# A change to a kernel

A Trainium2 kernel in raw Bass. Each change is traced through the code before it is run; then its result is given, and at the end why.

## The inputs

From the reference program:

~~~python
kernel_name = 'mk_recurrent_d1_jaxref_r8_a4db24'
_drawn_inputs = setup_inputs
def setup_inputs(seed: int=0):
    np.random.seed(seed)
    _w = jnp.asarray
    def _L0_attn_setup():
        import jax, jax.numpy as jnp
        import numpy as np
        MAX_WAVELENGTH = 10000.0
        NEG_INF = -1000000000.0
        def apply_rope(x):
            S, D = (x.shape[1], x.shape[-1])
            inv_freq = 1.0 / MAX_WAVELENGTH ** (jnp.arange(0, D, 2, dtype=jnp.float32) / D)
            t = jnp.arange(S, dtype=jnp.float32)[:, None] * inv_freq[None, :]
            emb = jnp.concatenate([t, t], axis=-1)
            cos = jnp.cos(emb)[None, :, None, :].astype(x.dtype)
            sin = jnp.sin(emb)[None, :, None, :].astype(x.dtype)
            x1, x2 = jnp.split(x, 2, axis=-1)
            rotated = jnp.concatenate([-x2, x1], axis=-1)
            return x * cos + rotated * sin
        key = jax.random.key(seed)
        k1, k2, k3 = jax.random.split(key, 3)
        B, S, dim = (2, 256, 128)
        x = jax.random.normal(k1, (B, S, dim), dtype=jnp.float32)
        w_qkv = jax.random.normal(k2, (dim, 3 * dim), dtype=jnp.float32) * dim ** (-0.5)
        w_proj = jax.random.normal(k3, (dim, dim), dtype=jnp.float32) * dim ** (-0.5)
        b_proj = jnp.zeros((dim,), dtype=jnp.float32)
        return {'x': x, 'w_qkv': w_qkv, 'w_proj': w_proj, 'b_proj': b_proj}
    _L0_attn_in = _L0_attn_setup()
    def _L0_ffn_setup():
        import jax, jax.numpy as jnp
        import numpy as np
        DIM = 128
        HIDDEN = 384
        SCALE = 1.0 / 127.0
        def _dequant(w_int, dtype):
            return w_int.astype(dtype) * jnp.asarray(SCALE, dtype)
        key = jax.random.key(seed)
        k_x, k_g, k_u, k_d = jax.random.split(key, 4)
        x = jax.random.normal(k_x, (4, 256, DIM), dtype=jnp.float32)
        w_gate = jax.random.randint(k_g, (HIDDEN, DIM), -127, 128, dtype=jnp.int32)
        w_up = jax.random.randint(k_u, (HIDDEN, DIM), -127, 128, dtype=jnp.int32)
        w_down = jax.random.randint(k_d, (DIM, HIDDEN), -127, 128, dtype=jnp.int32)
        return {'x': x, 'w_gate': w_gate, 'w_up': w_up, 'w_down': w_down}
    _L0_ffn_in = _L0_ffn_setup()
    _d = {'L0_attn_x': _L0_attn_in['x'], 'L0_attn_w_qkv': _L0_attn_in['w_qkv'], 'L0_attn_w_proj': _L0_attn_in['w_proj'], 'L0_attn_b_proj': _L0_attn_in['b_proj'], 'L0_ffn_w_gate': _L0_ffn_in['w_gate'], 'L0_ffn_w_up': _L0_ffn_in['w_up'], 'L0_ffn_w_down': _L0_ffn_in['w_down']}
    _x0 = _d['L0_attn_x']
    _d['L0_attn_x'] = jax.random.normal(jax.random.fold_in(jax.random.key(seed), 1), (8, 512, 128), dtype=_x0.dtype)
    del _x0
    return _d
def setup_inputs(seed=0):
    import zlib
    import numpy as np
    out = dict(_drawn_inputs(seed))
    spreads = {'L0_attn_b_proj': (0.0, 0.1)}
    factors = {}
    for name, (base, spread) in spreads.items():
        noise = np.random.default_rng([zlib.crc32(name.encode()), seed]).standard_normal(out[name].shape)
        drawn = base * np.exp(spread * noise) if base else spread * noise
        out[name] = jnp.asarray(drawn.astype(out[name].dtype))
    for name, factor in factors.items():
        out[name] = (out[name] * factor).astype(out[name].dtype)
    return out
~~~

## The kernel

This version passes the check below. Parts that the changes do not touch are left out, as marked.

~~~python
import concourse.bass as bass
from concourse import mybir
from contextlib import ExitStack
B, S, D = 8, 512, 128
H, DH = 16, 8
HID = 384
P = 128
TB = S // P
NT = B * TB
HC = HID // P
GH = 4
NG = H // GH
GROUPS = B * NG
NPROD = 6
ROWS = NPROD * DH
SHIFT_ROW = 96
PAIRS = ("hml", "hm", "h")
TILES = 10
RING = 3
M_BANK, O_BANK, X_BANK = 3, 6, 7
EPS = 1e-5
MASKED = -1.0e9
def wait(eng, sem, value):
    if isinstance(value, int) and value <= 0:
        return
    eng.wait_ge(sem, value)
def wait_apart(eng, sem, value, met, met_value):
    if not isinstance(value, int):
        value = eng.to_reg(value)
    eng.wait_ge(met, met_value)
    wait(eng, sem, value)
def exists(b, g):
    return not isinstance(b, int) or 0 <= NG * b + g < GROUPS
def attn_ffn_block(nc, x, w_qkv, w_proj, b_proj, w_gate, w_up, w_down,
                   cos_t, sin_t, ident_f, ident_h, mask_h, scratch, out):
    fp32 = mybir.dt.float32
    bf16 = mybir.dt.bfloat16
    i32 = mybir.dt.int32
    ALU = mybir.AluOpType
    ACT = mybir.ActivationFunctionType
    AX = mybir.AxisListType
    SCALE = float(DH) ** -0.5
# ... lines 43 to 45 left out
    with ctx:
        def sb(name, shape, dt=fp32):
            return ctx.enter_context(nc.sbuf_tensor(name, shape, dt))
        def sem(name):
            return ctx.enter_context(nc.semaphore(name))
        cosT, sinT = sb("cosT", [P, S]), sb("sinT", [P, S])
        idf, idh = sb("idf", [P, P]), sb("idh", [P, P], bf16)
        maskh = sb("maskh", [P, P], bf16)
        wqkv, wqk = sb("wqkv", [P, 3 * D]), sb("wqk", [P, 2, D])
        wp, bias = sb("wp", [P, D]), sb("bias", [P, D])
        wgT, wuT, wdT = sb("wgT", [P, HC, P]), sb("wuT", [P, HC, P]), sb("wdT", [P, HC, P])
        x_all = sb("x_all", [P, NT, D])
        gate_all = sb("gate_all", [P, NT, D])
        v_all = sb("v_all", [P, NT, D])
        stats, t6 = sb("stats", [P, NT, 6]), sb("t6", [P, 5, NT])
        mean, rstd = sb("mean", [P, NT]), sb("rstd", [P, NT])
        xnT = sb("xnT", [P, S])
        thf = sb("thf", [P, S])
        ropc, rops, roped, rest = (sb("ropc", [P, 2, S]), sb("rops", [P, 2, S]),
                                   sb("roped", [P, 2, S]), sb("rest", [P, 2, S]))
        parts = sb("parts", [P, 2, 2, 3, S], bf16)
        QA, KA = sb("QA", [P, NG, GH, S], bf16), sb("KA", [P, NG, GH, S], bf16)
        PT = sb("PT", [P, 2, GH, 1280])
        Vb = sb("Vb", [P, TB, 2, GH, 2, 32])
        rmax, nmax = sb("rmax", [P, 2, GH, TB]), sb("nmax", [P, 3, GH * TB])
        msp, mT = sb("msp", [P, 8, GH * TB], bf16), sb("mT", [3 * GH * TB, 2, P], bf16)
        OS, rl, AN, AT = sb("OS", [P, S]), sb("rl", [P, TB, 8]), sb("AN", [P, TB, D]), sb("AT", [P, S])
        sS, fo = sb("sS", [P, TB, D]), sb("fo", [P, TB, D])
        pt_flat = PT[:, :, :, :].rearrange("p a h c -> p (a h c)")
        xn = pt_flat[:, 0:S].rearrange("p (t d) -> p t d", d=D)
# ... lines 76 to 80 left out
        bank = [ctx.enter_context(nc.psum_tensor(f"bank{i}", [P, S], fp32)) for i in range(8)]
        idf_in, consts_in, wi_in, x_in = sem("idf_in"), sem("consts_in"), sem("wi_in"), [sem(f"x_in{i}") for i in range(4)]
        dve_prep, pool_prep = sem("dve_prep"), sem("pool_prep")
# ... lines 84 to 86 left out
        gate_done, up_done, th_ready, up_copied, t1_ready, h_ready = (
            sem("gate_done"), sem("up_done"), sem("th_ready"), sem("up_copied"), sem("t1_ready"), sem("h_ready"))
        down_done, thf_ready, g_stored = sem("down_done"), sem("thf_ready"), sem("g_stored")
        q_done, k_done, v_done, v_stored = sem("q_done"), sem("k_done"), sem("v_done"), sem("v_stored")
        q_roped, k_roped, roped_ready = sem("q_roped"), sem("k_roped"), sem("roped_ready")
        hi_ready, rest_ready, mid_ready, lo_ready = (
            sem("hi_ready"), sem("rest_ready"), sem("mid_ready"), sem("lo_ready"))
        parts_written = sem("parts_written")
        aug_in = [sem(f"aug_in{i}") for i in range(NG)]
        shift_in = [sem("shift_in0"), sem("shift_in1")]
        e_done, exp_done, m_done, red_done = sem("e_done"), sem("exp_done"), sem("m_done"), sem("red_done")
        masked, pv_done, o_copied, vb_ready = sem("masked"), sem("pv_done"), sem("o_copied"), sem("vb_ready")
        shift_chain, msp_ready, mt_done, mt_copied = (
            sem("shift_chain"), sem("msp_ready"), sem("mt_done"), sem("mt_copied"))
        tr_done, rl_ready, norm_ready, ant_done, at_copied = (
# ... lines 102 to 105 left out
        def at_parity(t, b):
            return t[:, b % 2] if isinstance(b, int) else t[:, bass.ds(b % 2, 1)].rearrange("p o q a s -> p (o q) a s")
        def exp_blocks(k):
            if k < 4:
                return [(0, k, 0)]
            if k < 8:
                return [(0, k - 4, 1), (384, k - 4, 3)]
            return [(0, 2 * (k - 8), 2), (256, 2 * (k - 8) + 1, 2)]
        def max_blocks(k):
            pair, r = divmod(k, 5)
            if r < 2:
                return [(0, 2 * pair + r, 3)]
            if r < 4:
                return [(0, 2 * pair + r - 2, 2), (384, 2 * pair + r - 2, 0)]
            return [(0, 2 * pair, 1), (256, 2 * pair + 1, 1)]
        def freed(b, g, k):
            tile = TILES * (g % NG) + k
            return b * (TILES * NG) + TILES * g + k + (0 if tile == 0 else 1 - RING)
        def ring(g, k):
            return (TILES * (g % NG) + k) % RING
        KEY_COL = {0: 0, 1: 512, 3: 896, 2: 1024}
        def attention_steps(eng, step, tail=lambda: None):
            step(-1, 2)
            tail()
            step(-1, 3)
            for g in range(2 * NG):
                step(g // NG, g % NG)
            with eng.Fori(2, B - 1) as b:
                for g in range(NG):
                    step(b, g)
            for g in range(NG):
                step(B - 1, g)
            for g in range(3):
                step(B, g)
        @block.sync
        def _(sp):
            def load_x(i):
                sp.dma_start(x_all[:, 8 * i:8 * i + 8, :], x_v[:, 8 * i:8 * i + 8, :]).then_inc(x_in[i], 16)
            sp.dma_start(wi[:, 0, :, :], w_gate.rearrange("(c p) k -> p c k", p=P)).then_inc(wi_in, 16)
            sp.dma_start(wi[:, 1, :, :], w_up.rearrange("(c p) k -> p c k", p=P)).then_inc(wi_in, 16)
            sp.dma_start(wi[:, 2, :, :], w_down.rearrange("p (c k) -> p c k", c=HC)).then_inc(wi_in, 16)
            for i in range(4):
                load_x(i)
            def write_parts(b):
                wait_apart(sp, parts_written, b * 96, wi_in, 48)
                wait_apart(sp, lo_ready, b + 1, wi_in, 48)
                row = 0
                for n, names in enumerate(PAIRS):
                    m = len(names)
                    dst_q = scratch[b, 0, row:row + m * DH].rearrange("(a d) h t -> (d h) a t", a=m)
                    dst_k = scratch[b, 1, row:row + m * DH].rearrange("(a d) h t -> (d h) a t", a=m)
                    sp.dma_start(dst_q, at_parity(parts, b)[:, 0, 0:m, :]).then_inc(parts_written, 16)
                    sp.dma_start(dst_k, at_parity(parts, b)[:, 1, n:n + 1, :].broadcast_to([P, m, S])).then_inc(parts_written, 16)
                    row += m * DH
            def load_aug(b, g):
                if not exists(b, g):
                    return
                bb, slot = b + g // NG, g % NG
                first = (slot // 2) * 8 + slot % 2
                wait_apart(sp, e_done, b * (TILES * NG) + TILES * (g - NG + 1), wi_in, 48)
                for side, dst in ((0, QA), (1, KA)):
                    sp.dma_start(dst[0:ROWS, slot, :, :],
                                 scratch[bb, side, :, first:first + 7:2, :]).then_inc(aug_in[slot], 16)
            def step(b, g):
                if not isinstance(b, int) or b >= 0:
                    load_aug(b, g + 3)
                if exists(b, g + 1):
                    gn = g + 1
                    wait_apart(sp, mt_copied, b * NG + gn + 1, wi_in, 48)
                    wait_apart(sp, e_done, b * (TILES * NG) + TILES * (gn - NG + 1), wi_in, 48)
                    for part in range(3):
                        sp.dma_start(QA[SHIFT_ROW + part:SHIFT_ROW + part + 1, gn % NG, :, :]
                                     .rearrange("o h (i q) -> o (h i) q", q=P),
                                     mT[16 * part:16 * part + 16, gn % 2, :]).then_inc(shift_in[gn % 2], 16)
                if isinstance(b, int) and b == 0 and g == 0:
                    sp.wait_ge(parts_written, 96 * B)
                if g == 0 and (not isinstance(b, int) or b >= 2):
                    store(b - 2)
            def store(b):
                wait_apart(sp, f_ready, b + 1, wi_in, 48)
                sp.dma_start(out_v[:, bass.ds(b * TB, TB), :], fo[:, :, :]).then_inc(out_written, 16)
            write_parts(0)
            sp.wait_ge(parts_written, 96)
            sp.wait_ge(pool_prep, 7)
            for g in range(3):
                load_aug(0, g)
            with sp.Fori(1, B - 1) as b:
                write_parts(b)
            attention_steps(sp, step, lambda: write_parts(B - 1))
            store(B - 1)
            wait(sp, out_written, 16 * B)
        @block.gpsimd
        def _(pool):
            nc.gpsimd.memset(QA[:, :, :, :], 0.0).then_inc(pool_prep, 1)
            nc.gpsimd.memset(KA[:, :, :, :], 0.0).then_inc(pool_prep, 1)
            pool.wait_ge(pool_prep, 2)
            nc.gpsimd.memset(KA[SHIFT_ROW:SHIFT_ROW + 3, :, :, :], 1.0).then_inc(pool_prep, 1)
            pool.wait_ge(pool_prep, 3)
            nc.gpsimd.memset(Vb[:, :, :, :, :, :], 0.0).then_inc(pool_prep, 1)
            pool.wait_ge(pool_prep, 4)
            nc.gpsimd.memset(msp[:, 3:8, :], 0.0).then_inc(pool_prep, 1)
            for gl in range(2):
                nc.gpsimd.memset(Vb[:, :, :, :, gl, 16 * gl + DH:16 * gl + 2 * DH], 1.0).then_inc(pool_prep, 1)
            def hidden(b):
                for c in range(HC):
                    wait(pool, t1_ready, b * HC + c + 1)
                    wait(pool, up_copied, b * HC + c + 1)
                    if c == 0:
                        wait(pool, down_done, b)
                    nc.gpsimd.tensor_tensor(hT[:, c, :], t1[:, c, :], ups[:, c, :], ALU.mult).then_inc(h_ready, 1)
            def low_parts(b):
                wait(pool, mid_ready, b + 1)
                nc.gpsimd.tensor_tensor(at_parity(parts, b)[:, :, 2, :], rest[:, :, :],
                                        at_parity(parts, b)[:, :, 1, :],
                                        ALU.subtract).then_inc(lo_ready, 1)
# ... lines 221 to 223 left out
            with pool.Fori(2, B) as b:
                hidden(b)
                low_parts(b - 1)
            def tail():
                low_parts(B - 1)
            def shift_parts(b, g):
                wait_apart(pool, mt_done, b * NG + g, pool_prep, 7)
                wait_apart(pool, red_done, b * (TILES * NG) + TILES * (g + 1), pool_prep, 7)
                flat = rmax[:, g % 2, :, :].rearrange("p h i -> p (h i)")
                for stage in range(5):
                    if stage == 0:
                        ins = nc.gpsimd.tensor_scalar(nmax[:, 0, :], flat, -1.0, None, ALU.mult)
                    elif stage == 1:
                        ins = nc.gpsimd.tensor_copy(msp[:, 0, :], nmax[:, 0, :])
                    elif stage == 2:
                        ins = nc.gpsimd.tensor_tensor(nmax[:, 1, :], nmax[:, 0, :], msp[:, 0, :], ALU.subtract)
                    elif stage == 3:
                        ins = nc.gpsimd.tensor_copy(msp[:, 1, :], nmax[:, 1, :])
                    else:
                        ins = nc.gpsimd.tensor_tensor(msp[:, 2, :], nmax[:, 1, :], msp[:, 1, :], ALU.subtract)
                    if stage < 4:
                        ins.then_inc(shift_chain, 1)
                        wait_apart(pool, shift_chain, b * (4 * NG) + 4 * g + stage + 1, pool_prep, 7)
                    else:
                        ins.then_inc(msp_ready, 1)
            def step(b, g):
                if g % 2 == 0 and exists(b, g):
                    half = g // 2
                    wait(pool, pv_done, b * (4 * NG) + 4 * (g - 2))
                    wait(pool, v_stored, B)
                    wait(pool, pool_prep, 7)
                    for gl in range(2):
                        src = v_all[:, bass.ds(b * TB, TB), :].rearrange(
                            "p t (f c a d) -> p t f c a d", f=2, c=GH, a=2)[:, :, half, :, gl, :]
                        nc.gpsimd.tensor_copy(Vb[:, :, half, :, gl, 16 * gl:16 * gl + DH], src).then_inc(vb_ready, 1)
                if exists(b, g):
                    par = g % 2
                    for j, after in ((0, 4), (1, 8), (3, 8), (2, 10)):
                        wait_apart(pool, exp_done, b * (TILES * NG) + TILES * g + after, pool_prep, 7)
                        blk = PT[:, par, :, KEY_COL[j]:KEY_COL[j] + P]
                        nc.gpsimd.affine_select(out=blk, in_=blk, compare_op=ALU.is_ge, fill=0.0, base=0,
                                                pattern=[[0, GH], [1, P]],
                                                channel_multiplier=-1).then_inc(masked, 1)
                if exists(b, g + 2):
                    shift_parts(b, g + 2)
                if g == 3 and (not isinstance(b, int) or 1 <= b < B):
                    finish(b - 1)
            def finish(b):
                wait(pool, s_ready, b + 1)
                pool.wait_ge(g_stored, B)
                wait(pool, out_written, b * 16)
                nc.gpsimd.tensor_tensor(sS[:, :, :], sS[:, :, :], gate_all[:, bass.ds(b * TB, TB), :],
                                        ALU.mult).then_inc(sg_ready, 1)
                wait(pool, sg_ready, b + 1)
                nc.gpsimd.tensor_tensor(fo[:, :, :], sS[:, :, :], x_all[:, bass.ds(b * TB, TB), :],
                                        ALU.add).then_inc(f_ready, 1)
            attention_steps(pool, step, tail)
            finish(B - 1)
        @block.scalar
        def _(act):
            act.dma_start(idf[:, :], ident_f).then_inc(idf_in, 16)
            for dst, src in ((wqkv[:, :], w_qkv), (wp[:, :], w_proj),
                             (bias[:, :], b_proj.rearrange("(o d) -> o d", o=1).broadcast_to([P, D])),
                             (cosT[:, :], cos_t), (sinT[:, :], sin_t), (idh[:, :], ident_h),
                             (maskh[:, :], mask_h)):
                act.dma_start(dst, src).then_inc(consts_in, 16)
            act.wait_ge(var_ready, 1)
            first = rstd[:, 0:2 * TB]
            nc.scalar.activation(first, first, ACT.Sqrt).then_inc(std_ready, 1)
            for w, dst in enumerate((wgT, wuT, wdT)):
                act.wait_ge(wT_done, w + 1)
                nc.scalar.activation(dst[:, :, :].rearrange("p c k -> p (c k)"), bank[2 + w][:, 0:HID],
                                     ACT.Copy, scale=0.5 if w == 2 else 1.0).then_inc(wT_ready, 1)
            def normed(b):
                wait(act, tp_done, b + 1)
                wait(act, v_done, b)
                nc.scalar.activation(xnT[:, :], bank[0][:, :], ACT.Copy).then_inc(xnT_ready, 1)
            def outer_tanh(b):
                wait(act, down_done, b + 1)
                wait(act, g_stored, b)
                nc.scalar.activation(thf[:, :], bank[1][:, :], ACT.Tanh, scale=0.5).then_inc(thf_ready, 1)
            def chunk(b, c):
                wait(act, gate_done, b * HC + c + 1)
                wait(act, t1_ready, (b - 1) * HC + c + 1)
                nc.scalar.activation(th[:, c, :], bank[2 + 2 * c][:, :], ACT.Tanh, scale=0.5).then_inc(th_ready, 1)
                wait(act, up_done, b * HC + c + 1)
                wait(act, h_ready, (b - 1) * HC + c + 1)
                nc.scalar.activation(ups[:, c, :], bank[3 + 2 * c][:, :], ACT.Copy).then_inc(up_copied, 1)
            def high_parts(b):
                wait(act, roped_ready, b + 1)
                wait(act, parts_written, (b - 1) * 96)
                nc.scalar.activation(at_parity(parts, b)[:, :, 0, :], roped[:, :, :], ACT.Copy).then_inc(hi_ready, 1)
            def mid_parts(b):
                wait(act, rest_ready, b + 1)
                nc.scalar.activation(at_parity(parts, b)[:, :, 1, :], rest[:, :, :], ACT.Copy).then_inc(mid_ready, 1)
            def store_v(b):
                wait(act, v_done, b + 1)
                nc.scalar.activation(v_all[:, bass.ds(b * TB, TB), :].rearrange("p t d -> p (t d)"),
                                     bank[4][:, :], ACT.Copy).then_inc(v_stored, 1)
            def batch(b, first):
                normed(b)
                if first:
# ... lines 326 to 343 left out
            def tail():
                high_parts(B - 1)
                mid_parts(B - 1)
                outer_tanh(B - 1)
            def copy_shift(b, g):
                wait(act, mt_done, b * NG + g + 1)
                wait(act, shift_in[g % 2], b * 96 + 48 * ((g - 2) // 2 + 1))
                nc.scalar.activation(mT[:, g % 2, :], bank[X_BANK][0:3 * GH * TB, 0:P // 2].bitcast(bf16),
                                     ACT.Copy).then_inc(mt_copied, 1)
            def copy_o(b, half):
                wait(act, pv_done, b * (4 * NG) + 8 * half + 8)
                wait(act, tr_done, b * 2 + half)
                nc.scalar.activation(OS[:, :], bank[O_BANK][:, :], ACT.Copy).then_inc(o_copied, 1)
            def step(b, g):
                for k in range(TILES):
                    if exists(b, g):
                        n = b * (TILES * NG) + TILES * g + k
                        wait(act, e_done, n + 1)
                        if k == 0:
                            wait(act, pv_done, b * (4 * NG) + 4 * (g - 1))
                        src = bank[ring(g, k)][:, :]
                        if k < 4:
                            dst = PT[:, g % 2, k, 0:512]
                        elif k < 8:
                            dst = PT[:, g % 2, k - 4, 512:1024]
                        else:
                            dst = PT[:, g % 2, 2 * (k - 8):2 * (k - 8) + 2, 1024:1280]
                            src = src.rearrange("p (h q) -> p h q", h=2)
                        nc.scalar.activation(dst, src, ACT.Exp, scale=SCALE).then_inc(exp_done, 1)
                    if k == 4 and exists(b, g + 1):
                        copy_shift(b, g + 1)
                    if k == 7 and g == 2 and (not isinstance(b, int) or b >= 1):
                        wait(act, ant_done, b)
                        wait(act, proj_done, b - 1)
                        nc.scalar.activation(AT[:, :], bank[X_BANK][:, :], ACT.Copy).then_inc(at_copied, 1)
                if g == 0 and (not isinstance(b, int) or b >= 1):
                    copy_o(b - 1, 1)
                if g == 2 and exists(b, g) and (not isinstance(b, int) or b >= 0):
                    copy_o(b, 0)
            attention_steps(act, step, tail)
        @block.vector
        def _(dve):
            dve.wait_ge(wi_in, 48)
            for w in range(3):
                nc.vector.tensor_scalar(wf[:, w, :, :], wi[:, w, :, :], 1.0 / 127.0, None,
                                        ALU.mult).then_inc(wf_ready, 1)
            n = [0]
            def link(ins):
                n[0] += 1
                ins.then_inc(dve_prep, 1)
                dve.wait_ge(dve_prep, n[0])
            def statistics(first, last):
                for i in range(first // 2, last // 2):
                    dve.wait_ge(x_in[i], 16)
                    with dve.Fori(2 * i, 2 * i + 2) as b:
                        for u in range(TB):
                            nc.vector.bn_stats(stats[:, b * TB + u, :], x_all[:, b * TB + u, :]).then_inc(dve_prep, 1)
                n[0] += (last - first) * TB
                dve.wait_ge(dve_prep, n[0])
                r = slice(first * TB, last * TB)
                me, se, mo, so = (stats[:, r, i] for i in (1, 2, 4, 5))
                nc.vector.tensor_tensor(t6[:, 0, r], me, mo, ALU.add).then_inc(dve_prep, 1)
                nc.vector.tensor_tensor(t6[:, 1, r], me, mo, ALU.subtract).then_inc(dve_prep, 1)
                nc.vector.tensor_tensor(t6[:, 2, r], se, so, ALU.add).then_inc(dve_prep, 1)
                n[0] += 3
                dve.wait_ge(dve_prep, n[0])
                nc.vector.tensor_scalar(mean[:, r], t6[:, 0, r], 0.5, None, ALU.mult).then_inc(dve_prep, 1)
                nc.vector.tensor_tensor(t6[:, 3, r], t6[:, 1, r], t6[:, 1, r], ALU.mult).then_inc(dve_prep, 1)
                nc.vector.tensor_scalar(t6[:, 4, r], t6[:, 2, r], 1.0 / D, EPS, ALU.mult,
                                        ALU.add).then_inc(dve_prep, 1)
                n[0] += 3
                dve.wait_ge(dve_prep, n[0])
                nc.vector.scalar_tensor_tensor(out=rstd[:, r], in0=t6[:, 3, r], scalar=0.25, in1=t6[:, 4, r],
                                               op0=ALU.mult, op1=ALU.add).then_inc(var_ready, 1)
            def invert(first, last, count):
                dve.wait_ge(std_ready, count)
                link(nc.vector.reciprocal(rstd[:, first * TB:last * TB], rstd[:, first * TB:last * TB]))
            statistics(0, 2)
            dve.wait_ge(consts_in, 7 * 16)
            for i in range(2):
                nc.vector.tensor_copy(wqk[:, i, :].rearrange("p (d h) -> p d h", d=DH),
                                      wqkv[:, i * D:(i + 1) * D].rearrange("p (h d) -> p d h", d=DH)
                                      ).then_inc(wf_ready, 1)
            link(nc.vector.tensor_scalar(wp[:, :], wp[:, :], 0.5, None, ALU.mult))
            link(nc.vector.tensor_scalar(bias[:, :], bias[:, :], 0.5, None, ALU.mult))
            invert(0, 2, 1)
            def normalise_in(b):
                wait(dve, tp_done, b)
                for u in range(TB):
                    last = nc.vector.tensor_scalar(xn[:, u, :], x_all[:, b * TB + u, :],
                                                   mean[:, bass.ds(b * TB + u, 1)],
                                                   rstd[:, bass.ds(b * TB + u, 1)], ALU.subtract, ALU.mult)
                last.then_inc(xn_ready, 1)
            def outer_gate(b):
                wait(dve, thf_ready, b + 1)
                nc.vector.scalar_tensor_tensor(out=gate_all[:, bass.ds(b * TB, TB), :].rearrange("p t d -> p (t d)"),
                                               in0=thf[:, :], scalar=1.0, in1=bank[1][:, :],
                                               op0=ALU.add, op1=ALU.mult).then_inc(g_stored, 1)
            def gate(b, c):
                wait(dve, th_ready, b * HC + c + 1)
                wait(dve, h_ready, (b - 1) * HC + c + 1)
                nc.vector.scalar_tensor_tensor(out=t1[:, c, :], in0=th[:, c, :], scalar=1.0, in1=bank[2 + 2 * c][:, :],
                                               op0=ALU.add, op1=ALU.mult).then_inc(t1_ready, 1)
            def rest_of(b):
                wait(dve, hi_ready, b + 1)
                wait(dve, lo_ready, b)
                nc.vector.tensor_tensor(rest[:, :, :], roped[:, :, :], at_parity(parts, b)[:, :, 0, :],
                                        ALU.subtract).then_inc(rest_ready, 1)
            def rope(b):
                for i, (done, roped_sem) in enumerate(((q_done, q_roped), (k_done, k_roped))):
                    wait(dve, done, b + 1)
                    if i == 0:
                        wait(dve, roped_ready, b)
                    nc.vector.tensor_tensor(ropc[:, i, :], bank[2 + i][:, :], cosT[:, :],
                                            ALU.mult).then_inc(roped_sem, 1)
                    nc.vector.tensor_tensor(rops[0:64, i, :], bank[2 + i][64:128, :], sinT[64:128, :],
                                            ALU.mult).then_inc(roped_sem, 1)
                    nc.vector.tensor_tensor(rops[64:128, i, :], bank[2 + i][0:64, :], sinT[0:64, :],
                                            ALU.mult).then_inc(roped_sem, 1)
                wait(dve, q_roped, b * 3 + 3)
                wait(dve, k_roped, b * 3 + 3)
                wait(dve, rest_ready, b)
                nc.vector.tensor_tensor(roped[:, :, :], ropc[:, :, :], rops[:, :, :],
                                        ALU.add).then_inc(roped_ready, 1)
            def batch(b, first, last=False):
                if not first:
                    outer_gate(b - 1)
# ... lines 471 to 486 left out
            def tail():
                rest_of(B - 1)
                outer_gate(B - 1)
            def normalise(b, half):
                wait(dve, tr_done, b * 2 + half + 1)
                v = bank[X_BANK][:, :].rearrange("p (t e w) -> p t e w", t=TB, w=2 * DH)
                nc.vector.reciprocal(rl[:, :, :], v[:, :, :, DH]).then_inc(rl_ready, 1)
                wait(dve, rl_ready, b * 2 + half + 1)
                wait(dve, ant_done, b)
                nc.vector.tensor_tensor(AN[:, :, 64 * half:64 * half + 64].rearrange("p t (e d) -> p t e d", d=DH),
                                        v[:, :, :, 0:DH],
                                        rl[:, :, :].rearrange("p t (e o) -> p t e o", o=1).broadcast_to([P, TB, 8, DH]),
                                        ALU.mult).then_inc(norm_ready, 1)
            def projected(b):
                wait(dve, proj_done, b + 1)
                wait(dve, f_ready, b)
                nc.vector.tensor_tensor(sS[:, :, :], bank[X_BANK][:, :].rearrange("p (t d) -> p t d", t=TB),
                                        bias[:, :].rearrange("p (o d) -> p o d", o=1).broadcast_to([P, TB, D]),
                                        ALU.add).then_inc(s_ready, 1)
            def step(b, g):
                later = not isinstance(b, int)
                for k in range(TILES):
                    if exists(b, g + 2):
                        n = b * (TILES * NG) + TILES * (g + 2) + k
                        wait(dve, m_done, n + 1)
                        if k == 0:
                            wait(dve, msp_ready, b * NG + g + 1)
                        src = bank[M_BANK + ring(g + 2, k)]
                        blocks = max_blocks(k)
                        if blocks[0][2] == 1:
                            last = nc.vector.tensor_reduce(rmax[:, g % 2, blocks[0][1]:blocks[0][1] + 2, 1],
                                                           src[:, :].rearrange("p (h q) -> p h q", h=2), AX.X, ALU.max)
                        else:
                            for col, h, i in blocks:
                                last = nc.vector.tensor_reduce(rmax[:, g % 2, h, i:i + 1], src[:, col:col + P * (i + 1)],
                                                               AX.X, ALU.max)
                        last.then_inc(red_done, 1)
                    if k == 6 and g == 1 and (later or b >= 1):
                        normalise(b - 1, 1)
                    if k == 6 and g == 3 and exists(b, g):
                        normalise(b, 0)
                    if k == 9 and g == 2 and (later or b >= 1):
                        projected(b - 1)
            attention_steps(dve, step, tail)
        @block.tensor
        def _(pe):
            pe.wait_ge(idf_in, 16)
            pe.wait_ge(wf_ready, 3)
            for w in range(3):
                for c in range(HC):
                    last = nc.tensor.transpose(bank[2 + w][:, c * P:(c + 1) * P], wf[:, w, c, :], idf[:, :])
                last.then_inc(wT_done, 1)
            pe.wait_ge(wT_ready, 3)
            pe.wait_ge(consts_in, 7 * 16)
            pe.wait_ge(wf_ready, 5)
            def transpose_in(b):
                wait(pe, xn_ready, b + 1)
                wait(pe, xnT_ready, b)
                for u in range(TB):
                    last = nc.tensor.transpose(bank[0][:, u * P:(u + 1) * P], xn[:, u, :], idf[:, :])
                last.then_inc(tp_done, 1)
# ... lines 548 to 555 left out
            def products(b):
# ... lines 557 to 559 left out
                for c in range(HC):
                    wait(pe, *free_gate[c])
                    nc.tensor.matmul(bank[2 + 2 * c][:, :], wgT[:, c, :], xnT[:, :], start=True,
                                     stop=True).then_inc(gate_done, 1)
                    wait(pe, *free_up[c])
                    nc.tensor.matmul(bank[3 + 2 * c][:, :], wuT[:, c, :], xnT[:, :], start=True,
                                     stop=True).then_inc(up_done, 1)
                wait(pe, t1_ready, b * HC + 1)
                nc.tensor.matmul(bank[2][:, :], wqk[:, 0, :], xnT[:, :], start=True, stop=True).then_inc(q_done, 1)
                wait(pe, up_copied, b * HC + 1)
                nc.tensor.matmul(bank[3][:, :], wqk[:, 1, :], xnT[:, :], start=True, stop=True).then_inc(k_done, 1)
                wait(pe, t1_ready, b * HC + 2)
                for u in range(TB):
# ... lines 573 to 585 left out
            def tail():
                pe.wait_ge(g_stored, B)
            def exp_tile(b, g, k):
                wait(pe, exp_done, freed(b, g, k))
                if k == 0:
                    wait(pe, shift_in[g % 2], b * 96 + 48 * (g // 2 + 1))
                for col, h, j in exp_blocks(k):
                    last = nc.tensor.matmul(bank[ring(g, k)][:, col:col + S - P * j],
                                            KA[:, g, h, P * j:P * (j + 1)], QA[:, g, h, P * j:S],
                                            start=True, stop=True)
                last.then_inc(e_done, 1)
            def max_tile(b, g, k):
                wait(pe, red_done, freed(b, g, k))
                slot = g % NG
                if k == 0:
                    wait(pe, aug_in[slot], (b + g // NG) * 32 + 32)
                for col, h, i in max_blocks(k):
                    dst = bank[M_BANK + ring(g, k)]
                    nc.tensor.matmul(dst[:, col:col + P * (i + 1)], QA[0:SHIFT_ROW, slot, h, P * i:P * (i + 1)],
                                     KA[0:SHIFT_ROW, slot, h, 0:P * (i + 1)], start=True, stop=False)
                    last = nc.tensor.matmul(dst[:, col + P * i:col + P * (i + 1)], idh[:, :], maskh[:, :],
                                            start=False, stop=True)
                last.then_inc(m_done, 1)
            def values(b, g, piece):
                j = (0, 1, 3, 2)[piece]
                gg = g % NG
                half, gl = gg // 2, gg % 2
                wait(pe, masked, b * (4 * NG) + 4 * g + piece + 1)
                if piece == 0 and gl == 0:
                    halves = b * 2 + g // 2
                    wait(pe, vb_ready, halves * 2 + 2)
                    wait(pe, o_copied, halves)
                for c in range(GH):
                    last = nc.tensor.matmul(bank[O_BANK][32 * c:32 * c + 32, P * j:S], Vb[:, j, half, c, gl, :],
                                            PT[:, gg % 2, c, KEY_COL[j]:KEY_COL[j] + S - P * j],
                                            start=(gl == 0 and piece == 0), stop=(gl == 1 and piece == 3))
                last.then_inc(pv_done, 1)
            def transpose_shift(b, g):
                wait(pe, msp_ready, b * NG + g + 1)
                before = {1: (norm_ready, b * 2 - 1), 2: (mt_copied, b * NG + g), 3: (norm_ready, b * 2),
                          4: (s_ready, b)}[g]
                wait(pe, *before)
                nc.tensor.transpose(bank[X_BANK][:, 0:P // 2].bitcast(bf16),
                                    msp[:, :, :].rearrange("p a m -> p (a m)"), idh[:, :]).then_inc(mt_done, 1)
            def transpose_sums(b, half):
                wait(pe, o_copied, b * 2 + half + 1)
# ... lines 632 to 647 left out
            def project(b):
                wait(pe, at_copied, b + 1)
                for u in range(TB):
                    last = nc.tensor.matmul(bank[X_BANK][:, u * P:(u + 1) * P], AT[:, u * P:(u + 1) * P], wp[:, :],
                                            start=True, stop=True)
                last.then_inc(proj_done, 1)
            def step(b, g):
                later = not isinstance(b, int)
                for k in range(TILES):
                    if exists(b, g):
                        exp_tile(b, g, k)
                    if exists(b, g + 2):
                        max_tile(b, g + 2, k)
                    if k in (1, 3, 4, 7) and exists(b, g - 1):
                        values(b, g - 1, (1, 3, 4, 7).index(k))
                    if k == 3 and exists(b, g + 1):
                        transpose_shift(b, g + 1)
                    if k == 6 and g == 1 and (later or b >= 1):
                        transpose_sums(b - 1, 1)
                    if k == 6 and g == 3 and exists(b, g):
                        transpose_sums(b, 0)
                    if k == 6 and g == 2 and (later or b >= 1):
                        transpose_back(b - 1)
                    if k == 9 and g == 2 and (later or b >= 1):
                        project(b - 1)
            pe.wait_ge(k_roped, 3 * B)
            pe.wait_ge(q_roped, 3 * B)
            pe.wait_ge(v_stored, B)
            pe.wait_ge(t1_ready, HC * B)
            pe.wait_ge(up_copied, HC * B)
            pe.wait_ge(pool_prep, 7)
            attention_steps(pe, step, tail)
def kernel(L0_attn_x, L0_attn_w_qkv, L0_attn_w_proj, L0_attn_b_proj, L0_ffn_w_gate, L0_ffn_w_up, L0_ffn_w_down):
    import numpy as np
    import ml_dtypes
    import concourse.bacc as bacc
    from concourse.bass_utils import run_bass_kernel_spmd as run
    freq = (1.0 / np.float32(10000.0) ** (np.arange(0, DH, 2, dtype=np.float32) / np.float32(DH))).astype(np.float32)
    angle = np.arange(S, dtype=np.float32)[None, :] * np.repeat(np.tile(freq, 2), H)[:, None]
    cos = np.cos(angle).astype(np.float32)
    sin = np.sin(angle).astype(np.float32)
    sin[P // 2:] *= np.float32(-1.0)
    rows = np.arange(P)
    consts = {
        "cos_t": cos, "sin_t": sin,
        "ident_f": np.eye(P, dtype=np.float32), "ident_h": np.eye(P, dtype=np.float32).astype(ml_dtypes.bfloat16),
        "mask_h": np.where(rows[None, :] > rows[:, None], MASKED, 0.0).astype(ml_dtypes.bfloat16),
    }
    arrays = {"x": L0_attn_x, "w_qkv": L0_attn_w_qkv, "w_proj": L0_attn_w_proj, "b_proj": L0_attn_b_proj,
              "w_gate": L0_ffn_w_gate, "w_up": L0_ffn_w_up, "w_down": L0_ffn_w_down, **consts}
    arrays = {f"in_{k}": np.ascontiguousarray(a) for k, a in arrays.items()}
    nc = bacc.Bacc("TRN2", target_bir_lowering=False, num_devices=1)
    args = [nc.dram_tensor(k, a.shape, mybir.dt.from_np(a.dtype), kind="ExternalInput").ap()
            for k, a in arrays.items()]
    scratch = nc.dram_tensor("scratch", (B, 2, ROWS, H, S), mybir.dt.bfloat16, kind="Internal").ap()
    out = nc.dram_tensor("out_y", (B, S, D), mybir.dt.float32, kind="ExternalOutput").ap()
    attn_ffn_block(nc, *args, scratch, out)
    r = run(nc, [arrays], core_ids=[0])
    return r.results[0]["out_y"]
~~~

## The check

Each version is built for the chip and then run in the instruction-level simulator with its race detector on. The run must end, and the outputs must be finite and agree with the reference within bounds. A version can fail by a data race, a semaphore race, a deadlock, NaN or inf, wrong values, a read of memory that it has not written, or a refusal by the build. The simulator fills memory that was never written with NaN and refuses most reads of bytes that still belong to an earlier tile. The race detector takes semaphore waits and drains, with what follows from them, as order. Queue order serves between TensorE's matmuls and transposes, except in the row-tile case below; on another engine it does not order a compute instruction's write after an earlier compute instruction's read, whatever the distance. It also counts as data races, when nothing orders them, two engines on one PSUM bank and 32-partition quadrant, reads included; two matmuls from different row tiles of one tiling mode into one bank and quadrant; and two Pool instructions in which different Q7 cores both read or both write the same 16 partitions, the cores being counted from each operand's start partition. A wait on an engine's compute instruction covers its earlier compute instructions. Most reads of SBUF or PSUM bytes last written under another tensor's name are refused, padding included.

## Change 1, to the kernel above

~~~diff
--- before.py
+++ after.py
@@ -13,7 +13,10 @@
 GROUPS = B * NG
 NPROD = 6
 ROWS = NPROD * DH
-SHIFT_ROW = 96
+SHIFT_ROW = ROWS
+SHIFTS = 3
+MASK_ROW = 64
+HALF = P // 2
 PAIRS = ("hml", "hm", "h")
 TILES = 10
 RING = 3
@@ -32,7 +35,7 @@
 def exists(b, g):
     return not isinstance(b, int) or 0 <= NG * b + g < GROUPS
 def attn_ffn_block(nc, x, w_qkv, w_proj, b_proj, w_gate, w_up, w_down,
-                   cos_t, sin_t, ident_f, ident_h, mask_h, scratch, out):
+                   cos_t, sin_t, ident_f, ident_h, fixed_rows, zero_rows, scratch, out):
     fp32 = mybir.dt.float32
     bf16 = mybir.dt.bfloat16
     i32 = mybir.dt.int32
@@ -50,7 +53,6 @@
             return ctx.enter_context(nc.semaphore(name))
         cosT, sinT = sb("cosT", [P, S]), sb("sinT", [P, S])
         idf, idh = sb("idf", [P, P]), sb("idh", [P, P], bf16)
-        maskh = sb("maskh", [P, P], bf16)
         wqkv, wqk = sb("wqkv", [P, 3 * D]), sb("wqk", [P, 2, D])
         wp, bias = sb("wp", [P, D]), sb("bias", [P, D])
         wgT, wuT, wdT = sb("wgT", [P, HC, P]), sb("wuT", [P, HC, P]), sb("wdT", [P, HC, P])
@@ -64,7 +66,7 @@
         ropc, rops, roped, rest = (sb("ropc", [P, 2, S]), sb("rops", [P, 2, S]),
                                    sb("roped", [P, 2, S]), sb("rest", [P, 2, S]))
         parts = sb("parts", [P, 2, 2, 3, S], bf16)
-        QA, KA = sb("QA", [P, NG, GH, S], bf16), sb("KA", [P, NG, GH, S], bf16)
+        QA, QH, KA = (sb(name, [P, NG, GH, S], bf16) for name in ("QA", "QH", "KA"))
         PT = sb("PT", [P, 2, GH, 1280])
         Vb = sb("Vb", [P, TB, 2, GH, 2, 32])
         rmax, nmax = sb("rmax", [P, 2, GH, TB]), sb("nmax", [P, 3, GH * TB])
@@ -91,7 +93,7 @@
         q_roped, k_roped, roped_ready = sem("q_roped"), sem("k_roped"), sem("roped_ready")
         hi_ready, rest_ready, mid_ready, lo_ready = (
             sem("hi_ready"), sem("rest_ready"), sem("mid_ready"), sem("lo_ready"))
-        parts_written = sem("parts_written")
+        parts_written, fixed_in, zeros_in = sem("parts_written"), sem("fixed_in"), sem("zeros_in")
         aug_in = [sem(f"aug_in{i}") for i in range(NG)]
         shift_in = [sem("shift_in0"), sem("shift_in1")]
         e_done, exp_done, m_done, red_done = sem("e_done"), sem("exp_done"), sem("m_done"), sem("red_done")
@@ -146,6 +148,12 @@
             sp.dma_start(wi[:, 2, :, :], w_down.rearrange("p (c k) -> p c k", c=HC)).then_inc(wi_in, 16)
             for i in range(4):
                 load_x(i)
+            for i, dst in enumerate((QA, QH, KA)):
+                sp.dma_start(dst[SHIFT_ROW:P, :, :, :].rearrange("p g h s -> p (g h) s"),
+                             fixed_rows[i].rearrange("p (o s) -> p o s", o=1)
+                             .broadcast_to([P - SHIFT_ROW, NG * GH, S])).then_inc(fixed_in, 16)
+            sp.dma_start(scratch[:, 0, SHIFT_ROW:SHIFT_ROW + SHIFTS, :, :].rearrange("b r h s -> b r (h s)"),
+                         zero_rows.rearrange("(o r) n -> o r n", o=1).broadcast_to([B, SHIFTS, H * S])).then_inc(zeros_in, 16)
             def write_parts(b):
                 wait_apart(sp, parts_written, b * 96, wi_in, 48)
                 wait_apart(sp, lo_ready, b + 1, wi_in, 48)
@@ -163,9 +171,9 @@
                 bb, slot = b + g // NG, g % NG
                 first = (slot // 2) * 8 + slot % 2
                 wait_apart(sp, e_done, b * (TILES * NG) + TILES * (g - NG + 1), wi_in, 48)
-                for side, dst in ((0, QA), (1, KA)):
-                    sp.dma_start(dst[0:ROWS, slot, :, :],
-                                 scratch[bb, side, :, first:first + 7:2, :]).then_inc(aug_in[slot], 16)
+                for side, dst, rows in ((0, QA, ROWS + SHIFTS), (1, KA, ROWS), (0, QH, ROWS)):
+                    sp.dma_start(dst[0:rows, slot, :, :],
+                                 scratch[bb, side, 0:rows, first:first + 7:2, :]).then_inc(aug_in[slot], 16)
             def step(b, g):
                 if not isinstance(b, int) or b >= 0:
                     load_aug(b, g + 3)
@@ -186,7 +194,8 @@
                 sp.dma_start(out_v[:, bass.ds(b * TB, TB), :], fo[:, :, :]).then_inc(out_written, 16)
             write_parts(0)
             sp.wait_ge(parts_written, 96)
-            sp.wait_ge(pool_prep, 7)
+            sp.wait_ge(fixed_in, 48)
+            sp.wait_ge(zeros_in, 16)
             for g in range(3):
                 load_aug(0, g)
             with sp.Fori(1, B - 1) as b:
@@ -196,13 +205,8 @@
             wait(sp, out_written, 16 * B)
         @block.gpsimd
         def _(pool):
-            nc.gpsimd.memset(QA[:, :, :, :], 0.0).then_inc(pool_prep, 1)
-            nc.gpsimd.memset(KA[:, :, :, :], 0.0).then_inc(pool_prep, 1)
-            pool.wait_ge(pool_prep, 2)
-            nc.gpsimd.memset(KA[SHIFT_ROW:SHIFT_ROW + 3, :, :, :], 1.0).then_inc(pool_prep, 1)
-            pool.wait_ge(pool_prep, 3)
             nc.gpsimd.memset(Vb[:, :, :, :, :, :], 0.0).then_inc(pool_prep, 1)
-            pool.wait_ge(pool_prep, 4)
+            pool.wait_ge(pool_prep, 1)
             nc.gpsimd.memset(msp[:, 3:8, :], 0.0).then_inc(pool_prep, 1)
             for gl in range(2):
                 nc.gpsimd.memset(Vb[:, :, :, :, gl, 16 * gl + DH:16 * gl + 2 * DH], 1.0).then_inc(pool_prep, 1)
@@ -227,8 +231,8 @@
             def tail():
                 low_parts(B - 1)
             def shift_parts(b, g):
-                wait_apart(pool, mt_done, b * NG + g, pool_prep, 7)
-                wait_apart(pool, red_done, b * (TILES * NG) + TILES * (g + 1), pool_prep, 7)
+                wait_apart(pool, mt_done, b * NG + g, pool_prep, 4)
+                wait_apart(pool, red_done, b * (TILES * NG) + TILES * (g + 1), pool_prep, 4)
                 flat = rmax[:, g % 2, :, :].rearrange("p h i -> p (h i)")
                 for stage in range(5):
                     if stage == 0:
@@ -243,7 +247,7 @@
                         ins = nc.gpsimd.tensor_tensor(msp[:, 2, :], nmax[:, 1, :], msp[:, 1, :], ALU.subtract)
                     if stage < 4:
                         ins.then_inc(shift_chain, 1)
-                        wait_apart(pool, shift_chain, b * (4 * NG) + 4 * g + stage + 1, pool_prep, 7)
+                        wait_apart(pool, shift_chain, b * (4 * NG) + 4 * g + stage + 1, pool_prep, 4)
                     else:
                         ins.then_inc(msp_ready, 1)
             def step(b, g):
@@ -251,7 +255,7 @@
                     half = g // 2
                     wait(pool, pv_done, b * (4 * NG) + 4 * (g - 2))
                     wait(pool, v_stored, B)
-                    wait(pool, pool_prep, 7)
+                    wait(pool, pool_prep, 4)
                     for gl in range(2):
                         src = v_all[:, bass.ds(b * TB, TB), :].rearrange(
                             "p t (f c a d) -> p t f c a d", f=2, c=GH, a=2)[:, :, half, :, gl, :]
@@ -259,7 +263,7 @@
                 if exists(b, g):
                     par = g % 2
                     for j, after in ((0, 4), (1, 8), (3, 8), (2, 10)):
-                        wait_apart(pool, exp_done, b * (TILES * NG) + TILES * g + after, pool_prep, 7)
+                        wait_apart(pool, exp_done, b * (TILES * NG) + TILES * g + after, pool_prep, 4)
                         blk = PT[:, par, :, KEY_COL[j]:KEY_COL[j] + P]
                         nc.gpsimd.affine_select(out=blk, in_=blk, compare_op=ALU.is_ge, fill=0.0, base=0,
                                                 pattern=[[0, GH], [1, P]],
@@ -284,8 +288,7 @@
             act.dma_start(idf[:, :], ident_f).then_inc(idf_in, 16)
             for dst, src in ((wqkv[:, :], w_qkv), (wp[:, :], w_proj),
                              (bias[:, :], b_proj.rearrange("(o d) -> o d", o=1).broadcast_to([P, D])),
-                             (cosT[:, :], cos_t), (sinT[:, :], sin_t), (idh[:, :], ident_h),
-                             (maskh[:, :], mask_h)):
+                             (cosT[:, :], cos_t), (sinT[:, :], sin_t), (idh[:, :], ident_h)):
                 act.dma_start(dst, src).then_inc(consts_in, 16)
             act.wait_ge(var_ready, 1)
             first = rstd[:, 0:2 * TB]
@@ -537,7 +540,7 @@
                     last = nc.tensor.transpose(bank[2 + w][:, c * P:(c + 1) * P], wf[:, w, c, :], idf[:, :])
                 last.then_inc(wT_done, 1)
             pe.wait_ge(wT_ready, 3)
-            pe.wait_ge(consts_in, 7 * 16)
+            pe.wait_ge(consts_in, 6 * 16)
             pe.wait_ge(wf_ready, 5)
             def transpose_in(b):
                 wait(pe, xn_ready, b + 1)
@@ -591,20 +594,22 @@
                     wait(pe, shift_in[g % 2], b * 96 + 48 * (g // 2 + 1))
                 for col, h, j in exp_blocks(k):
                     last = nc.tensor.matmul(bank[ring(g, k)][:, col:col + S - P * j],
-                                            KA[:, g, h, P * j:P * (j + 1)], QA[:, g, h, P * j:S],
+                                            KA[0:MASK_ROW, g, h, P * j:P * (j + 1)], QA[0:MASK_ROW, g, h, P * j:S],
                                             start=True, stop=True)
                 last.then_inc(e_done, 1)
             def max_tile(b, g, k):
                 wait(pe, red_done, freed(b, g, k))
                 slot = g % NG
                 if k == 0:
-                    wait(pe, aug_in[slot], (b + g // NG) * 32 + 32)
+                    wait(pe, aug_in[slot], (b + g // NG) * 48 + 48)
                 for col, h, i in max_blocks(k):
-                    dst = bank[M_BANK + ring(g, k)]
-                    nc.tensor.matmul(dst[:, col:col + P * (i + 1)], QA[0:SHIFT_ROW, slot, h, P * i:P * (i + 1)],
-                                     KA[0:SHIFT_ROW, slot, h, 0:P * (i + 1)], start=True, stop=False)
-                    last = nc.tensor.matmul(dst[:, col + P * i:col + P * (i + 1)], idh[:, :], maskh[:, :],
-                                            start=False, stop=True)
+                    dst, tokens = bank[M_BANK + ring(g, k)], slice(P * i, P * (i + 1))
+                    if i > 0:
+                        nc.tensor.matmul(dst[:, col:col + P * i], QA[0:MASK_ROW, slot, h, tokens],
+                                         KA[0:MASK_ROW, slot, h, 0:P * i], start=True, stop=True)
+                    for side, start in ((QA, P * i), (QH, P * i + HALF)):
+                        last = nc.tensor.matmul(dst[:, col + start:col + start + HALF], side[:, slot, h, tokens],
+                                                KA[:, slot, h, start:start + HALF], start=True, stop=True)
                 last.then_inc(m_done, 1)
             def values(b, g, piece):
                 j = (0, 1, 3, 2)[piece]
@@ -675,7 +680,7 @@
             pe.wait_ge(v_stored, B)
             pe.wait_ge(t1_ready, HC * B)
             pe.wait_ge(up_copied, HC * B)
-            pe.wait_ge(pool_prep, 7)
+            pe.wait_ge(pool_prep, 4)
             attention_steps(pe, step, tail)
 def kernel(L0_attn_x, L0_attn_w_qkv, L0_attn_w_proj, L0_attn_b_proj, L0_ffn_w_gate, L0_ffn_w_up, L0_ffn_w_down):
     import numpy as np
@@ -687,11 +692,18 @@
     cos = np.cos(angle).astype(np.float32)
     sin = np.sin(angle).astype(np.float32)
     sin[P // 2:] *= np.float32(-1.0)
-    rows = np.arange(P)
+    t, pos = np.arange(HALF)[:, None], np.arange(S)[None, :] % P
+    fixed = np.zeros((3, P - SHIFT_ROW, S), np.float32)
+    at = MASK_ROW - SHIFT_ROW
+    fixed[0, at:] = pos < t
+    fixed[1, at:] = np.where(pos < HALF, t == 0, pos - HALF < t)
+    fixed[2, at:] = np.where(pos % HALF >= t, MASKED, 0.0)
+    fixed[2, :SHIFTS] = 1.0
     consts = {
         "cos_t": cos, "sin_t": sin,
         "ident_f": np.eye(P, dtype=np.float32), "ident_h": np.eye(P, dtype=np.float32).astype(ml_dtypes.bfloat16),
-        "mask_h": np.where(rows[None, :] > rows[:, None], MASKED, 0.0).astype(ml_dtypes.bfloat16),
+        "fixed_rows": fixed.astype(ml_dtypes.bfloat16),
+        "zero_rows": np.zeros((SHIFTS, H * S), ml_dtypes.bfloat16),
     }
     arrays = {"x": L0_attn_x, "w_qkv": L0_attn_w_qkv, "w_proj": L0_attn_w_proj, "b_proj": L0_attn_b_proj,
               "w_gate": L0_ffn_w_gate, "w_up": L0_ffn_w_up, "w_down": L0_ffn_w_down, **consts}
@@ -699,7 +711,7 @@
     nc = bacc.Bacc("TRN2", target_bir_lowering=False, num_devices=1)
     args = [nc.dram_tensor(k, a.shape, mybir.dt.from_np(a.dtype), kind="ExternalInput").ap()
             for k, a in arrays.items()]
-    scratch = nc.dram_tensor("scratch", (B, 2, ROWS, H, S), mybir.dt.bfloat16, kind="Internal").ap()
+    scratch = nc.dram_tensor("scratch", (B, 2, ROWS + SHIFTS, H, S), mybir.dt.bfloat16, kind="Internal").ap()
     out = nc.dram_tensor("out_y", (B, S, D), mybir.dt.float32, kind="ExternalOutput").ap()
     attn_ffn_block(nc, *args, scratch, out)
     r = run(nc, [arrays], core_ids=[0])
~~~

### Trace

1. The hunks in diff order.
 - Constants: `SHIFT_ROW` 96 becomes 48; `SHIFTS = 3`, `MASK_ROW = 64`, `HALF = 64` are new.
 - Signature: `mask_h` goes, `fixed_rows` and `zero_rows` come.
 - SBUF: `maskh` goes, `QH` of `[P, NG, GH, S]` bf16 comes. Semaphores `fixed_in` and `zeros_in` come.
 - Sync: three DMAs into rows 48..127 of QA, QH, KA; one DMA of zeros into scratch rows 48..50; `load_aug` issues three DMAs, not two; the `pool_prep` wait becomes waits on `fixed_in` 48 and `zeros_in` 16.
 - Pool: three memsets go; waits at 7 become 4.
 - Scalar queue: the `maskh` load goes from the list that increments `consts_in`.
 - Tensor: one `consts_in` wait becomes `6 * 16`; exp matmuls take rows 0..63; max tiles become an unmasked part plus two 64-column halves; `aug_in` counts by 48; `pool_prep` 4.
 - Host: the fixed rows are built; scratch has 51 rows a side.

2. Space. QH adds 4*4*512*2 = 16384 bytes a partition; `maskh` frees 256. The printed tensors total about 201.6 KiB: 48 for x/gate/v, 48 for QA/QH/KA, 40 for PT, 16 for the rope buffers, 12 for parts, 8 for Vb, and about 29.6 for the rest. The Trainium skill's SBUF page leaves about 208 KiB usable. Lines 76 to 80, where `wi`, `wf`, `th` and others are named, are left out, so the total cannot be closed; the printed tensors fit.

3. First writes of QA, QH, KA. Rows 48..127 come from the fixed DMAs: destination `[80, 16, 512]`, source `[80, 1, 512]` broadcast to the same shape. Rows 0..47 come from `load_aug`. QA's load also covers rows 48..50, reading scratch rows 48..50 of side 0. Those were written by the `zero_rows` DMA, destination `[8, 3, 8192]`. Could the load overtake either DMA? `sp.wait_ge(fixed_in, 48)` and `sp.wait_ge(zeros_in, 16)` stand before the first `load_aug`, and 3*16 and 1*16 are the full counts. Ordered.

4. Do the zeroing load and the shift rows collide? The load for group g is issued at step g-3, and the shift DMA into QA rows 48..50 at step g-1. The shift waits on `mt_copied`, behind `mt_done`, `msp_ready`, `red_done` and `m_done`; that group's first max tile waits on `aug_in[slot]` at 48. The load has therefore landed before the shift is written. The max matmuls that read zeros there are also done by then. On reuse, slot g is reloaded after `e_done` reaches `TILES * (g - NG + 1)`, that is, after the exp tiles of group g-4, and its max tiles lie earlier still.

5. Count of `aug_in`: three DMAs of 16 per group, wait `(b + g // NG) * 48 + 48`. First trip b=0, g=0 wants 48; b=1 wants 96; b=7 wants 384. The next load of a slot is only issued after the previous one was consumed. The counts agree.

6. Does the mask come out right? For the lower keys, QA row 64+t holds `pos < t` and KA holds -1e9 where `pos % 64 >= t`. The product counts t in (q, k], so it is negative exactly where k > q, and zero for q >= 64. For the upper keys, QH has only t = 0 for q < 64, and KA masks every key at t = 0; for q >= 64 it counts t in (q-64, k-64]. Both are right. Rows 51..63 are zero in all three tensors. KA rows 48..50 are 1.0 against zeros in QA (max phase) and QH, and against the shifts in the exp phase. Values stay finite.

7. Matmul shapes and PSUM. For i = 3 the columns 0..383 are written by a 64-row matmul, then 384..447 and 448..511 by 128-row matmuls, each with `start=True, stop=True`. The PSUM page of the Trainium skill says such a start clears bits, not data; nothing accumulates afterwards, so the earlier columns keep their data. All the operands start at partition 0, so no two row tiles of one mode meet in the bank. Every output stays inside one bank.

8. `pool_prep`. Remaining increments: the Vb memset (1), the msp memset (2), two ones memsets (3, 4). Waits at 4 on Pool and Tensor are met. The ones memsets overlap Vb's zeros, and `pool.wait_ge(pool_prep, 1)` orders them.

9. `consts_in`. The list now has wqkv, wp, bias, cosT, sinT, idh: six DMAs of 16, so the semaphore ends at 96. Who waits on it? Tensor: `pe.wait_ge(consts_in, 6 * 16)`, met. Vector, after `statistics(0, 2)`: `dve.wait_ge(consts_in, 7 * 16)`. No hunk falls on that line: the hunk at 284 is on the scalar queue and the next, at 537, is on Tensor. Vector therefore still asks for 112.

10. Can anything else bring 112? In the earlier version the list had seven entries and gave exactly 7*16. `idf` increments its own `idf_in`. The new DMAs increment `fixed_in` and `zeros_in`, and the third one in `load_aug` increments `aug_in[slot]`. No other printed line increments `consts_in`; unprinted lines of batch and the like cannot be seen.

11. What follows. Vector passes the three `wf` scalings and `statistics(0, 2)`, then stops at the wait for 112. The two `tensor_copy` instructions into `wqk` never run, so `wf_ready` stays at 3, and Tensor stops at `pe.wait_ge(wf_ready, 5)`. `invert(0, 2, 1)` and all `xn_ready` increments are missing. The scalar engine does its Sqrt and its three weight copies, then waits on `tp_done` in `normed(0)`. Pool waits on `t1_ready` in `hidden`. Sync waits on `lo_ready` in `write_parts(0)`.

12. Does another fault show before the stop? The DMAs that do run write QA, QH, KA, scratch, weights and x, each into its own bytes, with no reader yet. Vector's `wf` precedes Tensor's transposes through `wf_ready` 3, and the weight copies follow `wT_done`. Nothing in the prologue fails first.

13. Weighing. The new mask arithmetic, the row layout and the new semaphores hold. The one count left behind is Vector's `7 * 16` against six DMAs, certain on every schedule and met in the prologue. The forecast is a hang with all engines waiting behind Vector; the residual doubt is the unprinted lines.

Verdict before the run: it deadlocks (chance of passing: 2 in 100).

### Result

The version deadlocked.

~~~text
DeadlockException: Deadlock detected!
simulate(): machine quiescent with 19 timeline(s) still parked — deadlock:
  core 0 I-1167: parked on SemWait { wait: SyncWait { sync_type: semaphore, id: 115, ant_name: Some("tp_done"), wait_mode: sem_ge_imm, wait_value: Some(1), wait_reg: None }, receive_overhead_ns: 8 }
  core 0 I-1959: parked on SemWait { wait: SyncWait { sync_type: semaphore, id: 101, ant_name: Some("consts_in"), wait_mode: sem_ge_imm, wait_value: Some(112), wait_reg: None }, receive_overhead_ns: 7 }
[cut]
~~~

## Trying a fix

Step 9 of the trace found this fault. The message's I-1959 is parked on `consts_in` at 112, Vector's `7 * 16`, while six loads bring 96. I-1167, parked on `tp_done` at 1, is the scalar engine's wait in `normed(0)` that step 11 names.

~~~diff
--- before.py
+++ after.py
@@ -423,5 +423,5 @@
                 link(nc.vector.reciprocal(rstd[:, first * TB:last * TB], rstd[:, first * TB:last * TB]))
             statistics(0, 2)
-            dve.wait_ge(consts_in, 7 * 16)
+            dve.wait_ge(consts_in, 6 * 16)
             for i in range(2):
                 nc.vector.tensor_copy(wqk[:, i, :].rearrange("p (d h) -> p d h", d=DH),
~~~

Six DMAs of 16 bring `consts_in` to exactly 96, so Vector passes, writes `wqk`, and `wf_ready` reaches 5 for Tensor. 96 is the full count, so every constant has landed. The other printed wait already asks for 96. The risk is a second fault that the early stop hid: the mask rows, the QH loads or the 64-column matmuls have not run yet, and left-out lines may hold another old count. The trace's steps 3 to 8 speak for them. Chance of passing: 83 in 100.

The patched version passed the check.

The pass confirms that nothing printed or left out needs `consts_in` above 96, and that no second fault in the check was hidden. The patched version was not run on a chip. It cures the fault and gives up nothing.

"so every constant has landed" is too wide: `idf` and the fixed rows count on `idf_in` and `fixed_in`. That the mask rows "have not run yet" is wrong for their loads: no wait stands before those DMAs on the sync queue, so they ran in the version that stopped; only the matmuls that read the rows had not run. Placing I-1167 in `normed(0)` guessed at left-out calls.

## Why change 1 failed

The deciding rule is arithmetic from the code: a `wait_ge` above the sum of all increments is never met. The Trainium skill's DMA page, where a completed DMA counts 16 in all, agrees. Before the change seven loads matched both waits. At the new full count the reads of `wqkv`, `wp` and `bias` stay ordered. A chip would hang too, since nothing else could raise the semaphore; not run.

The trace in hindsight. The forecast was right, by the true cause; steps 9 to 11 decided it. One clause is false, without effect on the verdict: step 12 says the DMAs that run have "no reader yet", but Vector reads `wi` and the first part of `x_all`, and Tensor reads `idf`, before the stop. Those reads are ordered by the waits on `wi_in` 48, `x_in[0]` 16 and `idf_in` 16, so its conclusion holds. Recounted: the printed tensors come to 206400 bytes, about 201.6 KiB; b=7 wants 7*48+48 = 384; `pool_prep` ends at 4.

Step 11 rested on left-out lines where it put the scalar engine in `normed(0)` and Pool in `hidden`; the message supports a wait on `tp_done` at 1 but names no engine. Step 10's doubt about unprinted increments is settled by the wait left unmet in the message. Step 2's open space total is settled by the patched version, which passes, as are the mask rows and the `aug_in` counts, in the simulator.

To carry over. When a load is removed from a list whose DMAs share one semaphore, recount the semaphore's final value and check every wait on it on every engine, including those in lines that the diff does not touch.
